# A change to a kernel

A Trainium2 kernel in raw Bass. Each change is traced through the code before it is run; then its result is given, and at the end why.

## The inputs

From the reference program:

~~~python
kernel_name = 'mk_xattn_ffn_d4_seqx_r8_3784f4'
~~~

The reference program's inputs, by name, type and shape:

~~~text
x: float32 [8, 256, 128]
ctx_1024: float32 [8, 512, 128]
fside_BxS2_0: float32 [8, 512]
mask_Bx1xSxS2_ik0: int32 [8, 1, 256, 512]
mask_BxS2_bf1: bool [8, 512]
L0_ffn_router_w: float32 [16, 128]
L0_ffn_router_b: float32 [16]
L0_ffn_w1: float32 [512, 128]
L0_ffn_b1: float32 [512]
L0_ffn_w2: float32 [128, 512]
L0_ffn_b2: float32 [128]
L1_xattn_Wv: float32 [128, 128]
L1_xattn_Wk: float32 [128, 128]
L1_xattn_Wq: float32 [128, 128]
L1_xattn_Wo: float32 [128, 128]
L1_xattn_bo: float32 [128]
L1_ffn_norm1_w: float32 [128]
L1_ffn_w1: float32 [512, 128]
L1_ffn_act_scale: float32 [1]
L1_ffn_act_bias: float32 [1]
L1_ffn_norm2_w: float32 [512]
L1_ffn_w2: float32 [128, 512]
L2_xattn_Wq: float32 [1024, 128]
L2_xattn_Wkv: float32 [2048, 128]
L2_xattn_Wout: float32 [128, 1024]
L2_xattn_b_out: float32 [128]
L2_ffn_wqkv: float32 [2, 128, 1536]
L2_ffn_q_scale: float32 [2, 64]
L2_ffn_k_scale: float32 [2, 64]
L2_ffn_wo: float32 [2, 512, 128]
L2_ffn_ln_g: float32 [2, 128]
L2_ffn_ln_b: float32 [2, 128]
L2_ffn_w1: float32 [2, 128, 682]
L2_ffn_b1: float32 [2, 682]
L2_ffn_w2: float32 [2, 341, 128]
L2_ffn_b2: float32 [2, 128]
L3_xattn_wq: float32 [128, 128]
L3_xattn_bq: float32 [128]
L3_xattn_wk: float32 [128, 128]
L3_xattn_bk: float32 [128]
L3_xattn_wv: float32 [128, 128]
L3_xattn_bv: float32 [128]
L3_xattn_wo: float32 [128, 128]
L3_xattn_bo: float32 [128]
L3_ffn_clip_x: float32 [1]
L3_ffn_clip_down: float32 [1]
L3_ffn_w_gate: float32 [352, 128]
L3_ffn_w_up: float32 [352, 128]
L3_ffn_w_down: float32 [128, 352]
~~~

## The kernel

This version passes the check below. Parts that the changes do not touch are left out, as marked.

~~~python
import numpy as np
import concourse.bass as bass
from concourse import mybir
from contextlib import ExitStack
F32 = mybir.dt.float32
BF16 = mybir.dt.bfloat16
I32 = mybir.dt.int32
U8 = mybir.dt.uint8
ACT = mybir.ActivationFunctionType
ALU = mybir.AluOpType
AX = mybir.AxisListType
P = 128
B = 8
D = 128
S = 256
KV = 512
TPB = S // P
CPB = KV // P
NT = B * TPB
PAIRS = B // 2
AHEAD = 2
HEADS = 16
# ... lines 23 to 26 left out
        self.sem = ctx.enter_context(nc.semaphore(name))
        self.before = 0
    def after(self, n):
        return self.sem, n + self.before
# ... lines 31 to 74 left out
        self.normed = sig("normed")
# ... lines 76 to 116 left out
        self.zeroed = sig("zeroed")
# ... lines 118 to 120 left out
        self.st_filled = sig("st_filled")
# ... lines 122 to 124 left out
        self.ones_ready = sig("ones_ready")
        self.ones_moved = sig("ones_moved")
# ... lines 127 to 188 left out
class Norm:
# ... lines 190 to 202 left out
        m, half = self.m, self.tiles // 2
# ... lines 204 to 212 left out
    def scale(self, dve, b, u, src):
        m = self.m
        for w, js in enumerate(self.halves):
            dve.wait_ge(*m.row_rstd.after(2 * b + w + 1))
            for j in js:
                dve.tensor_scalar(self.xn[u][:, j, :], src(j), self.mv[:, j, 0:1], self.rs[:, j:j + 1],
                                  ALU.subtract, ALU.mult).then_inc(m.normed.sem, 1)
    def pool(self, pool, b):
        m, half = self.m, self.tiles // 2
# ... lines 222 to 229 left out
def l0_cross_attention(m):
    nc, d, x, k = m.nc, m.dram, m.x, m.consts
    with ExitStack() as ctx:
        sb = lambda name, shape, dt=F32: sbuf(m, ctx, f"{name}_l0x", shape, dt)
        norm = Norm(m, ctx, NT, "l0x", buffers=1)
        ctxT = sb("ctxT", [P, (B + 1) * KV])
        rows = sb("rows", [P, (B + 1) * CPB, D])
# ... lines 237 to 240 left out
        pT = [sb(f"pT{j}", [P, CPB, P]) for j in range(TPB)]
# ... lines 242 to 244 left out
        s_ps = [psum(m, ctx, f"s_ps{j}_l0x", [P, KV]) for j in range(TPB)]
        t_ps = [psum(m, ctx, f"t_ps{j}_l0x", [P, KV]) for j in range(TPB)]
        y_ps = [psum(m, ctx, f"y_ps{u}_l0x", [P, TPB * D]) for u in range(2)]
        with nc.Block() as block:
# ... lines 249 to 259 left out
            def _(pool):
                pool.memset(xnT[:, B * S:], 0.0).then_inc(m.zeroed.sem, 1)
                norm.pool(pool, 0)
            @block.vector
            def _(dve):
                norm.vector(dve, 0, 0, lambda j: x[:, j, :])
                def find_max(b, u, j):
                    dve.wait_ge(*m.scores_ready.after(TPB * b + j + 1))
                    dve.tensor_reduce(nmax[:, u, j:j + 1], s_ps[j][:], AX.X, ALU.max, negate=True).then_inc(m.max_ready.sem, 1)
                for j in range(TPB):
                    find_max(0, 0, j)
                with dve.Fori(0, PAIRS) as i:
                    for u in range(2):
                        b = 2 * i + u
                        for j in range(TPB):
                            dve.wait_ge(*m.turned.after(TPB * b + j + 1))
                            dve.tensor_copy(pT[j][:].rearrange("p c t -> p (c t)"), t_ps[j][:]).then_inc(m.turned_copied.sem, 1)
# ... lines 277 to 288 left out
            def _(act):
# ... lines 290 to 294 left out
                act.wait_ge(*m.zeroed.after(1))
# ... lines 296 to 343 left out
def turn_all(m, pe, act, ring, first, src, dst, at0=0):
    for f in range(NT // 4):
        at = first(at0 + f)
        if pe is not None:
            pe.wait_ge(*m.normed.after(4 * f + 4))
# ... lines 349 to 355 left out
def l0_block_ffn(m):
# ... lines 357 to 361 left out
    with ExitStack() as ctx:
        sb = lambda name, shape, dt=F32: sbuf(m, ctx, f"{name}_l0f", shape, dt)
# ... lines 364 to 383 left out
        with nc.Block() as block:
# ... lines 385 to 395 left out
            def _(pool):
                pool.memset(chosenT[:], 0.0).then_inc(m.zeroed.sem, 1)
# ... lines 398 to 434 left out
            def _(act):
# ... lines 436 to 442 left out
                act.wait_ge(*m.zeroed.after(1))
# ... lines 444 to 503 left out
def head_attention(m, tag, hd, wq, wk, wv, wo, bo, bq=None, bk=None, bv=None, mask=None, key_mask=None, key_bias=None):
    nc, d, x, k = m.nc, m.dram, m.x, m.consts
    small = hd == D // HEADS
    G = 4 if small else 2
    NG = HEADS // G
# ... lines 509 to 516 left out
    masked = key_bias is None
    TURNS = B * S // 512
    DEEP, RING = (4, 2) if small else (2, 4)
# ... lines 520 to 526 left out
    after = {LAST: 2, SUMS: 3, OUT: 13} if small else {LAST: 1, SUMS: 2, OUT: 9}
# ... lines 528 to 535 left out
    assert max(after[f] for f in range(Q, V)) < UNITS - DEEP and max(after[f] for f in range(GROUP)) < UNITS - 1
    with ExitStack() as ctx:
        norm = Norm(m, ctx, NT, tag, buffers=1)
        sb = lambda name, shape, dt=F32: sbuf(m, ctx, f"{name}_{tag}", shape, dt)
# ... lines 540 to 555 left out
        pT = [sb(f"pT{n}", [P, G, CPB, S]) for n in range(2)]
        o = [sb(f"o{u}", [P, NG, S]) for u in range(2)]
        padded, first_zeros, later_zeros, zeros = [], [], [], [o[1][:], xnT[:, B * S:], nothing[:], invT[:]]
        if small:
            PAIR = HEADS // 2
            kT = [sb(f"kT{u}", [P, PAIR, KV], BF16) for u in range(2)]
# ... lines 562 to 564 left out
            parts = sb("parts", [P, 3, KV + S], BF16)
# ... lines 566 to 570 left out
            STACK = [(0, 0, 0), (8, 0, 1), (16, 1, 0), (24, 1, 1), (48, 0, 2), (56, 2, 0)]
# ... lines 572 to 598 left out
        s_ps = [psum(m, ctx, f"s_ps{n}_{tag}", [P, KV]) for n in range(DEEP)]
        t_ps = [psum(m, ctx, f"t_ps{n}_{tag}", [P, KV]) for n in range(2)]
        if not small:
            folds = s_ps + t_ps
            QUART = HEADS // 4
# ... lines 604 to 614 left out
        def unit_pT(n):
            h, j = divmod(n, TPB)
            return pT[h // G % 2][:, h % G, :, j * P:(j + 1) * P]
        cols512 = lambda f: slice(512 * f, 512 * f + 512)
        with nc.Block() as block:
            @block.sync
            def _(sp):
# ... lines 622 to 645 left out
                if small:
                    sp.wait_ge(*m.zeroed.after(NPADDED))
# ... lines 648 to 657 left out
                def stack(i, u):
                    b = 2 * i + u + 1
                    sp.wait_ge(*m.parts_split.after(2 * b + 1))
                    for w in range(2):
                        for row, _, of_k in STACK:
                            sp.dma_start(kT[1 - u][64 * w + row:64 * w + row + hd, :, :], parts[64 * w:64 * w + 64, of_k, 0:KV])\
                                .then_inc(m.stacked[1 - u].sem, 16)
                    if isinstance(i, int):
                        sp.wait_ge(*m.zeroed.after(NFIRST))
                    sp.wait_ge(*m.parts_split.after(2 * b + 2))
                    for w in range(2):
                        for row, of_q, _ in STACK:
                            sp.dma_start(q[1 - u][64 * w + row:64 * w + row + hd, w:HEADS:2, :],
                                         parts[64 * w:64 * w + 64, of_q, KV:KV + S]).then_inc(m.stacked[1 - u].sem, 16)
                if small:
                    sp.wait_ge(*m.zeroed.after(NK0))
                    stack(-1, 1)
                    sp.wait_ge(*m.zeroed.after(NFIRST + NLATER))
# ... lines 676 to 694 left out
            def _(pool):
                for t in padded + first_zeros[:1]:
                    pool.memset(t, 0.0).then_inc(m.zeroed.sem, 1)
                norm.pool(pool, 0)
                def split(i, u, side):
                    b = 2 * i + u + 1
                    src, cols = ((k_all[:], slice(0, KV)), (q_all[:, bass.ds(b * S, S)], slice(KV, KV + S)))[side]
                    at = 6 * b + 3 * side
                    nothing = zero[:, 0:cols.stop - cols.start]
                    pool.tensor_tensor(parts[:, 0, cols], src, nothing, ALU.add).then_inc(m.pool_step.sem, 1)
                    pool.wait_ge(*m.pool_step.after(at + 1))
                    pool.sem_inc(m.passed.sem, 1)
                    pool.tensor_tensor(rest[:, cols], src, parts[:, 0, cols], ALU.subtract).then_inc(m.pool_step.sem, 1)
                    pool.wait_ge(*m.pool_step.after(at + 2))
                    pool.tensor_tensor(parts[:, 1, cols], rest[:, cols], nothing, ALU.add).then_inc(m.pool_step.sem, 1)
                    pool.wait_ge(*m.pool_step.after(at + 3))
                    pool.tensor_tensor(parts[:, 2, cols], rest[:, cols], parts[:, 1, cols], ALU.subtract)\
                        .then_inc(m.parts_split.sem, 1)
                def split_inv(b):
                    part = lambda r: inv_parts[:, :, r, :]
                    heads = lambda t: t[:].rearrange("p (t h) -> p t h", h=HEADS)
# ... lines 716 to 723 left out
                if small:
                    pool.memset(first_zeros[1], 0.0).then_inc(m.zeroed.sem, 1)
                    pool.wait_ge(*m.zeroed.after(NK0))
                    pool.wait_ge(*ring.empty(*prepared(K)))
                    split(-1, 1, 0)
                    pool.memset(first_zeros[2], 0.0).then_inc(m.zeroed.sem, 1)
                    pool.wait_ge(*m.zeroed.after(NFIRST))
# ... lines 731 to 733 left out
                for t in later_zeros:
                    pool.memset(t, 0.0).then_inc(m.zeroed.sem, 1)
                pool.wait_ge(*m.zeroed.after(NFIRST + NLATER))
# ... lines 737 to 748 left out
            def _(dve):
# ... lines 750 to 766 left out
                if small:
                    for t in (v[0], v[1], pT[1]):
# ... lines 769 to 798 left out
                def convert_mask(i, u):
# ... lines 800 to 803 left out
                    else:
                        of = key_u8[:, bass.ds(b * KV, KV)].unsqueeze(1)
# ... lines 806 to 810 left out
                def maximum(i, u, n):
                    dve.wait_ge(*m.scores_ready.after(UNITS * (2 * i + u) + n + 1))
                    if n == 0:
                        dve.wait_ge(*(m.mask_ready.after(2 * i + u + 1) if masked else m.bias_moved[u].after(16 * (i + 1))))
                    dve.sem_inc(m.passed.sem, 1)
                    dve.tensor_tensor_reduce(out=minus_s[n % (2 * DEEP)][:], in0=s_ps[n % DEEP][:], in1=added(u, n), scale=-1.0, scalar=3e38,
                                             op0=ALU.add, op1=ALU.min, accum_out=nmax[:, u, n:n + 1]).then_inc(m.max_ready.sem, 1)
                if masked:
# ... lines 819 to 823 left out
                def attend(i, u, last=False):
                    b = 2 * i + u
                    for n in range(DEEP, UNITS + DEEP):
# ... lines 827 to 838 left out
                        if c == UNITS // 2 and masked:
# ... lines 840 to 849 left out
            def _(act):
                def drain(i, u, f, at, unused=False):
# ... lines 852 to 859 left out
                    if f == SUMS:
                        act.wait_ge(*ring.full(*at))
                        act.activation(invT[0:3 * HEADS, :], ring.bank(*at[1:])[0:3 * HEADS, 0:S], ACT.Copy).then_inc(ring.drains(*at[1:]), 1)
# ... lines 863 to 899 left out
                def exponential(i, u, n):
                    h, j = divmod(n, TPB)
                    act.wait_ge(*m.max_ready.after(UNITS * (2 * i + u) + n + 1))
                    act.activation(probs[n % (2 * DEEP)][:], minus_s[n % (2 * DEEP)][:], ACT.Exp, bias=nmax[:, u, n:n + 1], scale=-1.0,
# ... lines 904 to 927 left out
            def _(pe):
                def fold_bias():
                    pe.wait_ge(*m.loaded.after(16 * NLOAD))
                    pe.matmul(t_ps[0][0:1, 0:D], k["ones"][0:1, 0:1], bo_s[:], start=True, stop=False)
# ... lines 932 to 934 left out
                def group_outputs(i, u, f, at, halves=range(2)):
# ... lines 936 to 942 left out
                    for half in halves:
                        for c in range(half * CPB // 2, (half + 1) * CPB // 2):
                            for hh in range(G):
                                ins = pe.matmul(bank[W * hh:W * (hh + 1), 0:S], v[of][:, c, (G * g + hh) * W:(G * g + hh + 1) * W],
                                                pT[g % 2][:, hh, c, :], start=(c == 0), stop=(c == CPB - 1))
                    if 1 in halves:
                        ins.then_inc(ring.fills(*at[1:]), 1)
                def fill(i, u, f, at, unused=False):
# ... lines 951 to 956 left out
                    if f == SUMS:
                        pe.wait_ge(*m.inv_split.after(b + 1))
                        pe.wait_ge(*ring.free(*at))
                        for j in range(TPB):
                            ins = pe.matmul(bank[0:3 * HEADS, j * P:(j + 1) * P], inv_parts[:, j].rearrange("p r h -> p (r h)"), k["ident_bf"],
# ... lines 962 to 970 left out
                    elif f == OUT:
                        pe.wait_ge(*ring.free(*at))
                        pe.wait_ge(*ring.empty(at[0], at[1], at[2] + (order.index(OUT - 1) - order.index(OUT) if i is not PAIRS else -1)))
                        for j in range(TPB):
                            out = bank[:, j * D:(j + 1) * D]
                            pe.matmul(out, k["ones"][0:1, :], bo_s[:], start=True, stop=False)
# ... lines 977 to 998 left out
                def scores(i, u, n):
                    h, j = divmod(n, TPB)
                    out = s_ps[n % DEEP][:]
                    if small and n == 0:
                        pe.wait_ge(*m.stacked[u].after(16 * NSTACK * (i + 1)))
                    pe.matmul(out, q[u][:, h, j * P:(j + 1) * P], kT[u][:, h // 2, :] if small else ctxT[u][:], start=True, stop=True)\
# ... lines 1005 to 1008 left out
                else:
                    for n in range(4):
                        for h in range(QUART):
                            own, pair = slice(hd * (n % 2), hd * (n % 2 + 1)), n // 2 * QUART + h
                            ins = pe.matmul(folds[n][:, h * D:(h + 1) * D], wq_s[own, pair, :], wk_s[own, pair, :], start=True, stop=True)
                        ins.then_inc(m.weights_folded.sem, 1)
                for f in range(TURNS):
                    at = first(T0 + f)
                    pe.wait_ge(*m.normed.after(4 * f + 4))
# ... lines 1018 to 1040 left out
                pe.wait_ge(*m.zeroed.after(NFIRST + NLATER))
# ... lines 1042 to 1074 left out
        for s, n in ((m.loaded, 16 * NLOAD), (m.step, NSTEP), (m.ready_made, 1), (m.qk_loaded, 16 * NQK),
                     (m.zeroed, NFIRST + NLATER), (m.streamed[0], per_load * (PAIRS + 1)),
                     (m.streamed[1], per_load * (PAIRS + 1)), (m.mask_ready, B + 1 if masked else 0),
                     (m.bias_moved[0], 0 if masked else 16 * (PAIRS + 1)), (m.bias_moved[1], 0 if masked else 16 * (PAIRS + 1)),
# ... lines 1079 to 1085 left out
def pair_attention(m, tag, wq, wk, wv, wo, bo, bq=None, bk=None, bv=None, mask=None, mask_t=None, key_bias=None):
    nc, d, x, k = m.nc, m.dram, m.x, m.consts
    HD, PP = D // HEADS, HEADS // 2
    T = B * PP
    LEAD = 7
    NST, NV = 3, 2
# ... lines 1092 to 1101 stand in the diff
    for b in range(B):
        if b == 0:
            jobs += [(-100, 0, K, 0, 0), (-100, 1, XT, 0, 0), (-100, 2, Q, 0, 0)]
        elif b == 1:
            jobs += [(-LEAD, 0, XT, 1, 0), (-LEAD, 2, Q, 1, 0), (1 - LEAD, 0, K, 1, 0)]
# ... lines 1107 to 1116 left out
    with ExitStack() as ctx:
        sb = lambda name, shape, dt=F32: sbuf(m, ctx, f"{name}_{tag}", shape, dt)
# ... lines 1119 to 1121 left out
        xnT = [sb(f"xnT{u}", [P, S]) for u in range(2)]
        wq_s, wk_s, wv_s, wo_s, bo_s = sb("wq", [P, P]), sb("wk", [P, P]), sb("wv", [P, P]), sb("wo", [P, D]), sb("bo", [1, D])
        ctxT = [sb(f"ctxT{u}", [P, KV]) for u in range(3)]
# ... lines 1125 to 1131 stand in the diff
        nmax = [sb(f"nmax{u}", [P, TPB, 2, 4]) for u in range(2)]
        mrest = sb("mrest", [P, TPB, 2, 4])
        mparts = sb("mparts", [P, TPB, 2, 3, 4], BF16)
        mT = [sb(f"mT{u}", [24, S], BF16) for u in range(2)]
        pT = [sb(f"pT{u}", [P, 2, CPB, S]) for u in range(4)]
        o = [sb(f"o{u}", [P, 4, S]) for u in range(2)]
        inv = sb("inv", [P, TPB, HEADS])
# ... lines 1139 to 1141 left out
        if masked:
# ... lines 1143 to 1145 left out
            maskT_b = [sb(f"maskT_b{u}", [P, CPB, S], BF16) for u in range(2)]
        if biased:
            kb, kb_rest, kb_parts = sb("kb", [B, KV]), sb("kb_rest", [B, KV]), sb("kb_parts", [B, 3, KV], BF16)
            kb_rows = sb("kb_rows", [3 * B, KV], BF16)
        st_ps = [psum(m, ctx, f"st_ps{n}_{tag}", [P, 2, 512]) for n in range(2)]
        s_ps = [psum(m, ctx, f"s_ps{n}_{tag}", [P, KV]) for n in range(2)]
        pv_ps = psum(m, ctx, f"pv_ps_{tag}", [P, 512])
        misc = psum(m, ctx, f"misc_{tag}", [P, 512])
        NQK = 32 + (32 if bq is not None else 0) + (16 if biased else 0)
        NLOAD = 48 + (16 if bq is not None else 0)
        unit = lambda t, i: 4 * (t + LEAD) + i
# ... lines 1157 to 1166 left out
        def split_k(eng, step, at):
            split(eng, step, at, k_all[:], lambda r: parts[:, r, 0:KV], rest[:, 0:KV], zero[:], m.k_split)
        def split_q(eng, step, at):
            split(eng, step, at, q_all[:], lambda r: parts[:, r, KV:], rest[:, KV:], zero[:, 0:S], m.q_split)
        with nc.Block() as block:
            @block.sync
            def _(sp):
# ... lines 1174 to 1181 left out
                def stack_k(b):
                    sp.wait_ge(*m.k_split.after(b + 1))
                    if b >= NST:
                        sp.wait_ge(*m.st_filled.after(4 * PP * (b - NST + 1)))
                    for w in range(2):
# ... lines 1187 to 1196 stand in the diff
                load_ctx(0)
                sp.dma_start(wq_s[:], wq).then_inc(m.qk_loaded.sem, 16)
                if bq is not None:
                    for dst, src in ((bk_s, bk), (bq_s, bq)):
                        sp.dma_start(dst[:], src.rearrange("o (p n) -> (o p) n", n=1)).then_inc(m.qk_loaded.sem, 16)
                if biased:
                    sp.dma_start(kb[:], key_bias).then_inc(m.qk_loaded.sem, 16)
                if masked:
# ... lines 1205 to 1216 stand in the diff
                stack_k(0)
                load_ctx(1)
                if masked:
# ... lines 1220 to 1224 left out
                    sp.dma_start(bv_s[:], bv.rearrange("o (p n) -> (o p) n", n=1)).then_inc(m.loaded.sem, 16)
                load_ctx(2)
                if masked:
# ... lines 1228 to 1242 stand in the diff
                        if 3 <= b:
                            sp.wait_ge(*m.misc_filled.after(number[V, b - 3, 0] + 1))
                            load_ctx(b)
# ... lines 1246 to 1248 left out
                    if b < B:
                        stack_q(b)
                        if masked and b >= 2:
                            sp.wait_ge(*m.mask_ready.after(b - 1))
                            load_mask(b)
                    if b <= B:
                        move_max(b - 1, 0)
                        if masked and 2 <= b < B:
# ... lines 1257 to 1259 left out
            def _(pool):
# ... lines 1261 to 1263 left out
                def convert_mask(b):
                    pool.wait_ge(*landed(m.mask_landed, b, 16))
                    if b >= 2:
                        for n in range(2):
                            pool.wait_ge(*m.s_drained[n].after(2 * PP * (b - 1)))
                    pool.tensor_scalar(mask_b[b % 2][:], mask_i[b % 2][:], 0.0, MASKED, ALU.is_equal, ALU.mult).then_inc(m.mask_ready.sem, 1)
                def convert_mask_t(b):
                    pool.wait_ge(*landed(m.mask_t_landed, b, 16))
                    if b >= 2:
                        pool.wait_ge(*m.st_filled.after(4 * PP * (b - 1)))
                    pool.tensor_scalar(maskT_b[b % 2][:], maskT_i[b % 2][:], 0.0, MASKED, ALU.is_equal, ALU.mult)\
                        .then_inc(m.mask_t_ready.sem, 1)
                def split_keys(b):
                    pool.wait_ge(*m.misc_drained.after(number[K, b, 0] + 1))
                    pool.wait_ge(*landed(m.stack_landed, b - 1, STACKED))
                    split_k(pool, m.pool_step, 6 * (b - 1) + 3 * (b == 1))
                def split_queries(b):
                    pool.wait_ge(*m.misc_drained.after(number[Q, b, 0] + 1))
                    pool.wait_ge(*landed(m.stack_landed, b - 1, STACKED))
                    split_q(pool, m.pool_step, 6 * (b - 1) + 3 * (b != 1))
                def split_max(b, half):
# ... lines 1285 to 1287 left out
                    if n >= 1:
                        pool.wait_ge(*m.misc_filled.after(number[MX, (n - 1) // 2, (n - 1) % 2] + 1))
                    part = lambda r: mparts[:, :, :, r, :]
# ... lines 1291 to 1303 stand in the diff
                for b in range(B):
                    if b >= 2:
                        order.append((8 * b - 20.9, power, (b,)))
                    if b >= 1:
                        order.append((8 * b - 17.5 if b > 1 else -5.5, split_keys, (b,)))
                        order.append((8 * b - 14.8 if b > 1 else -6.5, split_queries, (b,)))
                        if masked:
                            order.append((8 * b - 14.7 if b > 1 else -5.4, convert_mask, (b,)))
                    if masked:
# ... lines 1313 to 1317 left out
            def _(dve):
# ... lines 1319 to 1326 left out
                def scale(b):
# ... lines 1328 to 1330 left out
                    for j in range(TPB):
                        dve.tensor_scalar(xn[b % 2][:, j, :], x[:, TPB * b + j, :], mv[:, b, j, 0:1], rs[:, b, j:j + 1],
                                          ALU.subtract, ALU.mult).then_inc(m.normed.sem, 1)
                def maximum(t, i):
                    b, p = divmod(t, PP)
# ... lines 1336 to 1340 left out
                    if masked and i == 0 and p == 0:
# ... lines 1342 to 1344 left out
                    if masked:
                        dve.tensor_tensor_reduce(out=junk[n % 2][:], in0=s_ps[n % 2][:], in1=mask_b[b % 2][:, j, :], scale=-1.0, scalar=3e38,
                                                 op0=ALU.add, op1=ALU.min, accum_out=to).then_inc(m.s_drained[n % 2].sem, 1)
                    else:
                        dve.tensor_reduce(to, s_ps[n % 2][:], AX.X, ALU.max, negate=True).then_inc(m.s_drained[n % 2].sem, 1)
                def normalise(b, j):
                    heads = misc[:].rearrange("p (h w) -> p h w", w=32)
                    dve.wait_ge(*m.misc_filled.after(number[OT, b, j] + 1))
                    dve.reciprocal(inv[:, j, :], heads[:, :, HD]).then_inc(m.sums_inverted.sem, 1)
                    dve.wait_ge(*m.sums_inverted.after(TPB * b + j + 1))
                    dve.tensor_tensor(on[:, j, :].rearrange("p (h e) -> p h e", e=HD), heads[:, :, 0:HD],
                                      inv[:, j, :].unsqueeze(2).to_broadcast([P, HEADS, HD]), ALU.mult).then_inc(m.misc_drained.sem, 1)
                def add_output(b):
                    dve.wait_ge(*m.misc_filled.after(number[OUT, b, 0] + 1))
# ... lines 1359 to 1364 stand in the diff
                scale(0)
                dve.wait_ge(*m.zeroed.after(1))
                dve.wait_ge(*m.qk_loaded.after(NQK))
                if bq is not None:
                    dve.tensor_scalar(bq_s[:], bq_s[:], SC, None, ALU.mult).then_inc(m.ready_made.sem, 1)
                if biased:
# ... lines 1371 to 1380 left out
                for t in range(-LEAD, LAST_SLOT + 1):
                    for i in range(4):
                        if t + LEAD < T:
                            maximum(t + LEAD, i)
# ... lines 1385 to 1395 left out
            @block.scalar
            def _(act):
                def exponential(t, s):
# ... lines 1399 to 1405 stand in the diff
                    act.wait_ge(*m.pv_done.after(group + 1))
                    act.activation(o[b % 2][:, g, :], pv_ps[:, 0:S], ACT.Copy).then_inc(m.pv_copied.sem, 1)
                def drain(job, b, half):
# ... lines 1409 to 1425 left out
                        else:
                            act.activation(k_all[:], misc[:], ACT.Identity, bias=bk_s[:, 0:1]).then_inc(m.misc_drained.sem, 1)
                    if job == V:
# ... lines 1429 to 1435 stand in the diff
                        n = 2 * b + half
                        if n >= 2:
                            act.wait_ge(*landed(m.max_moved, n - 2, 32))
                        act.activation(mT[n % 2][:], misc[0:24, 0:S], ACT.Copy).then_inc(m.misc_drained.sem, 1)
# ... lines 1440 to 1442 left out
                    act.wait_ge(*m.qk_loaded.after(NQK))
                drain(K, 0, 0)
# ... lines 1445 to 1453 stand in the diff
                        if i == 0 and 0 <= t - 1 < T:
                            exponential(t - 1, 1)
# ... lines 1456 to 1463 left out
            def _(pe):
                def fill(job, b, half):
# ... lines 1466 to 1468 left out
                    if job == XT:
                        pe.wait_ge(*m.normed.after(TPB * (b + 1)))
# ... lines 1471 to 1486 left out
                    if job == MX:
                        pe.wait_ge(*m.max_split.after(2 * b + half + 1))
                        for j in range(TPB):
                            ins = pe.matmul(misc[0:24, j * P:(j + 1) * P], mparts[:, j].rearrange("p w r n -> p (w r n)"), k["ident_bf"],
# ... lines 1491 to 1498 left out
                    if job == OUT:
                        if bv is not None and b == 0:
                            pe.wait_ge(*m.turned_copied.after(1))
                        for j in range(TPB):
                            out = misc[:, j * D:(j + 1) * D]
# ... lines 1504 to 1526 stand in the diff
                    n = 4 * t + i
                    if p == 0 and i == 0:
# ... lines 1529 to 1536 stand in the diff
                    pe.wait_ge(*m.exp_done.after(2 * (2 * group + 1) + c // 2 + 1))
                    if c == 0:
# ... lines 1539 to 1542 left out
                    for hh in range(4):
                        ins = pe.matmul(pv_ps[32 * hh:32 * hh + 32, 0:S], v[b % NV][:, c, (4 * g + hh) * 32:(4 * g + hh + 1) * 32],
                                        pT[(2 * group + hh // 2) % 4][:, hh % 2, c, :], start=(c == 0), stop=(c == CPB - 1))
# ... lines 1546 to 1550 left out
                if bv is not None:
                    pe.wait_ge(*m.loaded.after(NLOAD))
                    pe.matmul(pv_ps[0:1, 0:D], k["ones"][0:1, 0:1], bo_s[:], start=True, stop=False)
                    pe.matmul(pv_ps[0:1, 0:D], bv_s[:], wo_s[:], start=False, stop=True).then_inc(m.turned.sem, 1)
                    pe.wait_ge(*m.turned_copied.after(1))
                for t in range(-LEAD, LAST_SLOT + 1):
                    for i in range(4):
# ... lines 1558 to 1566 stand in the diff
                            outputs((t - 2) // 2, 2 * (t % 2) + i // 2)
# ... lines 1568 to 1574 stand in the diff
                     (m.s_filled[0], 2 * T), (m.s_filled[1], 2 * T), (m.s_drained[0], 2 * T), (m.s_drained[1], 2 * T),
                     (m.st_filled, 4 * T), (m.exp_done, 2 * T), (m.pv_done, T // 2), (m.pv_copied, T // 2),
                     (m.misc_filled, len(jobs)), (m.misc_drained, len(jobs)), (m.sums_inverted, NT), (m.ready_made, int(bq is not None)),
# ... lines 1578 to 1581 left out
        for n, s in enumerate(m.stack_landed):
            s.before += STACKED * len(range(n, B, NST))
        if masked:
# ... lines 1585 to 1598 left out
def l1_bit_ffn(m):
# ... lines 1600 to 1605 left out
    with ExitStack() as ctx:
        sb = lambda name, shape, dt=F32: sbuf(m, ctx, f"{name}_l1f", shape, dt)
# ... lines 1608 to 1634 left out
        with nc.Block() as block:
# ... lines 1636 to 1656 left out
            def _(dve):
# ... lines 1658 to 1673 left out
                def quantise(s, n, at, tiles, rows, src, weight, r, dst, summed, width):
                    dve.tensor_tensor(r[:, rows, :], src[:, rows, :], weight[:].unsqueeze(1).to_broadcast([P, tiles, width]), ALU.mult)\
# ... lines 1676 to 1694 left out
                def round_rows(s, at, tiles, tile, r, dst, rows):
                    for j in range(tiles):
                        row = r[:, tile(j), :]
                        dve.tensor_scalar(row, row, qs[s][:, tile(j)], MAGIC, ALU.mult, ALU.add).then_inc(m.step.sem, 1)
                    dve.wait_ge(*m.step.after(at + tiles))
                    dve.tensor_scalar(dst[:, rows, :], r[:, rows, :], MAGIC, QMAX, ALU.subtract, ALU.min).then_inc(m.x_quantised.sem, 1)
                dve.wait_ge(*m.normed.after(NT))
                quantise(0, 1, SETUP, NT, slice(0, NT), xn, n1w, xr, xq, NT, D)
                round_rows(0, SETUP + 6, NT, lambda j: slice(j, j + 1), xr, xq, slice(0, NT))
                def quantise_hidden(i):
                    at = SETUP + 6 + NT + ROW_STEPS * i
                    rows = slice(0, TS) if isinstance(i, int) and i == 0 else bass.ds(TS * i, TS)
# ... lines 1707 to 1719 left out
            def _(act):
                for j in range(NT):
                    act.wait_ge(*m.normed.after(j + 1))
# ... lines 1723 to 1754 left out
            def _(pe):
                pe.wait_ge(*m.ready_made.after(1))
                pe.matmul(w_ps[:], k["ones"], wsum[:], start=True, stop=True).then_inc(m.max_spread.sem, 1)
                pe.wait_ge(*m.x_quantised.after(1))
                for u in range(2):
                    for j in range(NT // 2):
                        ins = pe.transpose(t_ps[u][:].bitcast(BF16)[:, j * P:(j + 1) * P], xq[:, u * NT // 2 + j, :], k["ident_bf"])
# ... lines 1762 to 1770 left out
                def output(i):
                    pe.wait_ge(*m.x_quantised.after(i + 2))
                    for u in range(2):
                        pe.wait_ge(*m.turned_copied.after(2 * i + u + 1))
                        for j in range(2):
                            for c in range(HC):
                                ins = pe.transpose(t_ps[u][:].bitcast(BF16)[:, (j * HC + c) * P:(j * HC + c + 1) * P],
                                                   hq[:, bass.ds(TS * i + 2 * u + j, 1), c * P:(c + 1) * P].rearrange("p t n -> p (t n)"),
                                                   k["ident_bf"])
# ... lines 1780 to 1800 left out
    half, tiles = D // 2, NT // 2
# ... lines 1802 to 1814 left out
def local_attention(m, layer):
    nc, d, x, k = m.nc, m.dram, m.x, m.consts
    NH, HD = 8, 64
    INNER = NH * HD
    NG = NH // 2
    BAND = 3 * P
    TILES = (slice(0, P), slice(P, BAND))
    DEEP, RING = 2, 4
# ... lines 1823 to 1831 left out
    after = {QK: 1, QK + 1: 1, QK + 2: 2, QK + 3: 2, LAST: 1, SUMS: 2, TURN: 1, TURN + 1: 3, TURN + 2: 3, TURN + 3: 4, SPREAD: 5,
             SPREAD + 1: 5, V: 4, V + 1: 6, OUT: 6}
# ... lines 1834 to 1840 left out
    with ExitStack() as ctx:
        sb = lambda name, shape, dt=F32: sbuf(m, ctx, f"{name}_l2a{layer}", shape, dt)
        wqkv = sb("wqkv", [P, 3 * INNER])
        wo = sb("wo", [P, NG, D])
        scales = sb("scales", [P, 2, HD])
        ta, tb = sb("ta", [P, 2, TPB, HD]), sb("tb", [P, 2, TPB, HD])
# ... lines 1847 to 1849 left out
        qk = sb("qk", [P, TPB, 2, NH, HD])
# ... lines 1851 to 1853 left out
        own, other = sb("own", [P, TPB, 2, NH, HD]), sb("other", [P, TPB, 2, NH, HD])
        q = [sb(f"q{u}", [P, NH, S]) for u in range(2)]
        kT = [sb(f"kT{u}", [P, NG, S]) for u in range(2)]
# ... lines 1857 to 1860 left out
        inv_parts = sb("inv_parts", [P, TPB, 3, HEADS], BF16)
# ... lines 1862 to 1864 left out
        pT = [sb(f"pT{n}", [P, 2, 3, P]) for n in range(2)]
# ... lines 1866 to 1868 left out
        s_ps = [psum(m, ctx, f"s_ps{n}_l2a{layer}", [P, 512]) for n in range(DEEP)]
# ... lines 1870 to 1877 left out
        def other_half(eng, j, w):
            for hf in range(2):
                to, of = slice(32 * hf, 32 * hf + 32), slice(32 - 32 * hf, 64 - 32 * hf)
                eng.tensor_tensor(other[:, j, w, :, to], qk[:, j, w, :, of], tb[:, w, j, to].unsqueeze(1).to_broadcast([P, NH, 32]),
                                  ALU.mult).then_inc(m.rotated.sem, 1)
        with nc.Block() as block:
# ... lines 1884 to 1892 left out
            def _(pool):
                zeros = [hT[:, B * S:], o[1][:], nothing[:], inv_parts[:], invT[:]] + [t[:] for t in q]
                for t in zeros:
                    pool.memset(t, 0.0).then_inc(m.zeroed.sem, 1)
                pool.memset(sums[:, 1], 1.0).then_inc(m.zeroed.sem, 1)
                pool.wait_ge(*m.ready_made.after(6))
                pool.sem_inc(m.passed.sem, 1)
                pool.wait_ge(*m.zeroed.after(8))
# ... lines 1901 to 1912 left out
                def rotate(b, at):
# ... lines 1914 to 1920 left out
                    for j in range(TPB):
                        cols = slice(j * 2 * NH, (j + 1) * 2 * NH)
# ... lines 1923 to 1937 left out
            def _(dve):
                shift_tokens(m, None, dve, None, ring, first, hb)
                dve.wait_ge(*m.loaded.after(64))
                for w, (a, bb) in enumerate((("rot_qa", "rot_qb"), ("rot_ka", "rot_kb"))):
                    sc = lambda lo, n: scales[:, w, lo:lo + n].unsqueeze(1).to_broadcast([P, TPB, n])
                    fa = k[a].rearrange("p (t e) -> p t e", e=HD)
                    fb = k[bb].rearrange("p (t e) -> p t e", e=HD)
                    dve.tensor_tensor(ta[:, w], fa, sc(0, HD), ALU.mult).then_inc(m.ready_made.sem, 1)
# ... lines 1946 to 1949 left out
                dve.memset(pT[(NG - 1) % 2][:], 0.0).then_inc(m.ready_made.sem, 1)
                dve.wait_ge(*m.zeroed.after(8))
                dve.sem_inc(m.passed.sem, 1)
                def sum_squares(b, j):
                    dve.wait_ge(*m.h_squared.after(TPB * b + j + 1))
                    dve.tensor_reduce(ss[:, j, :], sq[:, j].rearrange("p (h e) -> p h e", e=HD), AX.X, ALU.add)\
# ... lines 1956 to 1958 left out
                def own_part(b, j, at):
# ... lines 1960 to 1964 left out
                    dve.tensor_tensor(own[:, j], qk[:, j], ta[:, :, j, :].unsqueeze(2).to_broadcast([P, 2, NH, HD]), ALU.mult)\
                        .then_inc(m.step.sem, 1)
                def normalise(b, j):
# ... lines 1968 to 1978 left out
                    dve.tensor_tensor(heads, heads, rn[:, j * 2 * NH:(j + 1) * 2 * NH].unsqueeze(2).to_broadcast([P, 2 * NH, HD]),
                                      ALU.mult).then_inc(m.normed.sem, 1)
# ... lines 1981 to 2006 left out
                def maxima(i, u, n):
                    dve.wait_ge(*m.scores_ready.after(NH * (2 * i + u) + n + 1))
                    dve.sem_inc(m.passed.sem, 1)
                    for j, cols in enumerate(TILES):
                        dve.tensor_tensor_reduce(out=minus_s[n % (2 * DEEP)][:, cols], in0=s_ps[n % DEEP][:, cols], in1=k["band"][:, cols],
# ... lines 2012 to 2015 left out
                def attend(i, u, left=2):
                    b = 2 * i + u
                    at = lambda f: turn(i, u, f)
                    for n in range(DEEP, NH + DEEP):
# ... lines 2020 to 2025 left out
                        dve.tensor_copy(pT[c // 2 % 2][:, c % 2].rearrange("p c t -> p (c t)"), t_ps[c % 2][:, 0:BAND])\
# ... lines 2027 to 2046 left out
            def _(act):
# ... lines 2048 to 2052 left out
                def drain(i, u, f, at, unused=False):
# ... lines 2054 to 2062 left out
                    if TURN <= f < V and (f - TURN) % 2 == 0:
                        cols = slice((f - TURN) // 2 * P, ((f - TURN) // 2 + 1) * P)
# ... lines 2065 to 2067 left out
                        act.activation(q[1 - u][HD:P, 1:NH:2, cols], bank[HD:P], ACT.Copy).then_inc(ring.drains(*at[1:]), 1)
# ... lines 2069 to 2076 left out
                    if f == SUMS:
                        act.wait_ge(*ring.full(*at))
                        act.activation(invT[0:3 * HEADS, :], ring.bank(*at[1:])[0:3 * HEADS, 0:S], ACT.Copy).then_inc(ring.drains(*at[1:]), 1)
# ... lines 2080 to 2087 left out
                act.wait_ge(*m.zeroed.after(8))
# ... lines 2089 to 2126 left out
            def _(pe):
# ... lines 2128 to 2140 left out
                pe.wait_ge(*m.zeroed.after(8))
                def fill(i, u, f, at, prepares=None, unused=False):
# ... lines 2143 to 2155 left out
                    elif f < V:
                        j, w = divmod(f - TURN, 2)
                        pe.wait_ge(*m.normed.after(TPB * (b + 1) + j + 1))
# ... lines 2159 to 2245 left out
def gelu_ffn(m, layer):
# ... lines 2247 to 2252 left out
    with ExitStack() as ctx:
        sb = lambda name, shape, dt=F32: sbuf(m, ctx, f"{name}_l2f{layer}", shape, dt)
# ... lines 2255 to 2273 left out
        with nc.Block() as block:
# ... lines 2275 to 2334 left out
            def _(pe):
                shift_tokens(m, pe, None, None, ring, first, hb)
                for f in range(TURNS):
                    at = first(SHIFTS + f)
                    pe.wait_ge(*m.normed.after(4 * f + 4))
# ... lines 2340 to 2370 left out
def l2_local_transformer(m):
    nc, x = m.nc, m.x
    with ExitStack() as ctx:
        norm = Norm(m, ctx, NT, "l2t", buffers=1, dummies=TPB)
        y, m.y_padded = norm.xn[0], norm.padded[0]
        with nc.Block() as block:
# ... lines 2377 to 2380 left out
            def _(dve):
                norm.vector(dve, 0, 0, lambda j: x[:, j, :])
                dve.memset(m.y_padded[:, 0:TPB, :], 0.0).then_inc(m.zeroed.sem, 1)
                dve.wait_ge(*m.normed.after(NT))
                dve.wait_ge(*m.zeroed.after(1))
# ... lines 2386 to 2398 left out
def l3_quantised_ffn(m):
# ... lines 2400 to 2407 left out
    with ExitStack() as ctx:
        sb = lambda name, shape, dt=F32: sbuf(m, ctx, f"{name}_l3f", shape, dt)
# ... lines 2410 to 2428 left out
        with nc.Block() as block:
# ... lines 2430 to 2444 left out
            def _(dve):
# ... lines 2446 to 2487 left out
                dve.wait_ge(*m.normed.after(NT))
# ... lines 2489 to 2512 left out
                with dve.Fori(0, NB // 2) as i:
                    for u in range(2):
                        n = 2 * i + u
                        dve.wait_ge(*m.pv_done.after(n + 1))
                        dve.tensor_tensor(part[u][:], y_ps[u][:].rearrange("p (t d) -> p t d", d=D),
                                          dB[:].unsqueeze(1).to_broadcast([P, TB, D]), ALU.mult).then_inc(m.pv_copied.sem, 1)
# ... lines 2519 to 2639 left out
    half = np.arange(0, 64, 2, dtype=f)
# ... lines 2641 to 2699 left out
~~~

## The check

Each version is built for the chip and then run in the instruction-level simulator with its race detector on. The run must end, and the outputs must be finite and agree with the reference within bounds. A version can fail by a data race, a semaphore race, a deadlock, NaN or inf, wrong values, a read of memory that it has not written, or a refusal by the build. The simulator fills memory that was never written with NaN and refuses most reads of bytes that still belong to an earlier tile.

## Change 1, to the kernel above

~~~diff
--- before.py
+++ after.py
@@ -1092,10 +1092,11 @@
     biased, masked = key_bias is not None, mask is not None
     MASKED = -1e20
     STACK = [(0, 0, 0), (8, 0, 1), (16, 1, 0), (24, 1, 1), (32, 0, 2), (40, 2, 0)]
-    R1 = 48 + (3 if biased else 0)
-    R2 = R1 + 3
-    STACKED = 16 * (4 * len(STACK) + (2 if biased else 0))
-    ONES_MOVED = 16 * 2 * NST * (2 if biased else 1)
+    R0 = 48 + (3 if biased else 0)
+    R1 = 112
+    R2 = R1 + 6
+    STACKED = 16 * (4 * len(STACK) + (1 if biased else 0))
+    ONES_MOVED = 16 * NST * (3 if biased else 2)
     SC = HD ** -0.5
     XT, Q, K, V, MX, OT, ONT, OUT = range(8)
     jobs = []
@@ -1125,7 +1126,8 @@
         q_all, k_all = sb("q_all", [P, S]), sb("k_all", [P, KV])
         rest, parts, zero = sb("rest", [P, KV + S]), sb("parts", [P, 3, KV + S], BF16), sb("zero", [P, KV])
         kT = [sb(f"kT{u}", [P, PP, KV], BF16) for u in range(NST)]
-        q = [sb(f"q{u}", [P, PP, S], BF16) for u in range(NST)]
+        q = [sb(f"q{u}", [P, HEADS, S], BF16) for u in range(NST)]
+        nil = sb("nil", [16, KV], BF16)
         ones = sb("ones", [8, KV], BF16)
         v = [sb(f"v{u}", [P, CPB, HEADS * 32]) for u in range(NV)]
         junk = [sb(f"junk{u}", [P, KV]) for u in range(2)]
@@ -1187,10 +1189,10 @@
                         for row, _, of_k in STACK:
                             sp.dma_start(kT[b % NST][64 * w + row:64 * w + row + HD, :, :], parts[64 * w:64 * w + 64, of_k, 0:KV])\
                                 .then_inc(m.stack_landed[b % NST].sem, 16)
-                    for w in range(2 if biased else 0):
+                    if biased:
                         if b == 0:
                             sp.wait_ge(*m.bias_moved[0].after(16))
-                        sp.dma_start(kT[b % NST][64 * w + 48:64 * w + 51, :, :],
+                        sp.dma_start(kT[b % NST][48:51, :, :],
                                      kb_rows[3 * b:3 * b + 3, :].unsqueeze(1).to_broadcast([3, PP, KV]))\
                             .then_inc(m.stack_landed[b % NST].sem, 16)
                 sp.dma_start(wk_s[:], wk).then_inc(m.qk_loaded.sem, 16)
@@ -1205,12 +1207,12 @@
                     load_mask(0)
                 sp.wait_ge(*m.ones_ready.after(1))
                 for n in range(NST):
-                    for w in range(2):
-                        sp.dma_start(kT[n][64 * w + R1:64 * w + R2, :, :], ones[0:3, :].unsqueeze(1).to_broadcast([3, PP, KV]))\
-                            .then_inc(m.ones_moved.sem, 16)
-                        if biased:
-                            sp.dma_start(q[n][64 * w + 48:64 * w + 51, :, :], ones[0:3, 0:S].unsqueeze(1).to_broadcast([3, PP, S]))\
-                                .then_inc(m.ones_moved.sem, 16)
+                    sp.dma_start(kT[n][R1:R2, :, :], ones[0:6, :].unsqueeze(1).to_broadcast([6, PP, KV])).then_inc(m.ones_moved.sem, 16)
+                    sp.dma_start(kT[n][R0:64, :, :], nil[0:64 - R0, :].unsqueeze(1).to_broadcast([64 - R0, PP, KV]))\
+                        .then_inc(m.ones_moved.sem, 16)
+                    if biased:
+                        sp.wait_ge(*m.zeroed.after(2 + n))
+                        sp.dma_start(q[n][48:51, :, :], ones[0:3, 0:S].unsqueeze(1).to_broadcast([3, HEADS, S])).then_inc(m.ones_moved.sem, 16)
                 if biased:
                     sp.wait_ge(*m.bias_split.after(1))
                     sp.dma_start(kb_rows[:], kb_parts[:]).then_inc(m.bias_moved[0].sem, 16)
@@ -1228,15 +1230,16 @@
                     load_mask_t(1)
                 def stack_q(b):
                     sp.wait_ge(*m.q_split.after(b + 1))
+                    sp.wait_ge(*m.zeroed.after(1 + NST))
                     for w in range(2):
                         for row, of_q, _ in STACK:
-                            sp.dma_start(q[b % NST][64 * w + row:64 * w + row + HD, :, :], parts[64 * w:64 * w + 64, of_q, KV:])\
+                            sp.dma_start(q[b % NST][64 * w + row:64 * w + row + HD, w:HEADS:2, :], parts[64 * w:64 * w + 64, of_q, KV:])\
                                 .then_inc(m.stack_landed[b % NST].sem, 16)
                 def move_max(b, half):
                     n = 2 * b + half
                     sp.wait_ge(*m.misc_drained.after(number[MX, b, half] + 1))
                     for w in range(2):
-                        sp.dma_start(q[b % NST][64 * w + R1:64 * w + R2, 4 * half:4 * half + 4, :], mT[n % 2][12 * w:12 * w + 12, :])\
+                        sp.dma_start(q[b % NST][R1 + 3 * w:R1 + 3 * w + 3, 8 * half + w:8 * half + 8:2, :], mT[n % 2][12 * w:12 * w + 12, :])\
                             .then_inc(m.max_moved[n % 2].sem, 16)
                 for b in range(1, B + 2):
                     if b < B:
@@ -1291,13 +1294,16 @@
                     nothing = zero[:, 0:TPB * 8].rearrange("p (t w n) -> p t w n", t=TPB, w=2)
                     split(pool, m.inv_step, 3 * n, nmax[n % 2][:], part, mrest[:], nothing, m.max_split)
                 pool.memset(zero[:], 0.0).then_inc(m.zeroed.sem, 1)
+                pool.memset(q[0][:], 0.0).then_inc(m.zeroed.sem, 1)
                 power(0)
                 if masked:
                     convert_mask(0)
                 power(1)
+                for n in range(1, NST):
+                    pool.memset(q[n][:], 0.0).then_inc(m.zeroed.sem, 1)
                 for u in range(NV):
                     pool.memset(v[u][:], 0.0).then_inc(m.zeroed.sem, 1)
-                pool.wait_ge(*m.zeroed.after(1 + NV))
+                pool.wait_ge(*m.zeroed.after(1 + NST + NV))
                 for u in range(NV):
                     pool.memset(v[u][:].rearrange("p c (h w) -> p (c h) w", w=32)[:, :, HD:HD + 1], 1.0).then_inc(m.zeroed.sem, 1)
                 order = []
@@ -1359,6 +1365,7 @@
                     rows = x[:, TPB * b:TPB * (b + 1), :]
                     dve.tensor_tensor(rows, misc[:, 0:S].rearrange("p (t e) -> p t e", e=D), rows, ALU.add).then_inc(m.misc_drained.sem, 1)
                 moments(0)
+                dve.memset(nil[:], 0.0)
                 dve.memset(ones[:], 1.0).then_inc(m.ones_ready.sem, 1)
                 moments(1)
                 done = 0
@@ -1399,7 +1406,8 @@
                     act.wait_ge(*m.st_filled.after(4 * t + 2 * s + 2))
                     if t >= 4 and s == 0:
                         act.wait_ge(*m.pv_done.after((t - 4) // 2 + 1))
-                    act.activation(pT[t % 4][:, :, 2 * s:2 * s + 2, :].rearrange("p w c t -> p w (c t)"), st_ps[s][:], ACT.Exp)\
+                    act.activation(pT[t % 4][:, :, 2 * s:2 * s + 2, :].rearrange("p w c t -> p c w t"),
+                                   st_ps[s][:].rearrange("p c (w t) -> p c w t", w=2), ACT.Exp)\
                         .then_inc(m.exp_done.sem, 1)
                 def copy_outputs(group):
                     b, g = divmod(group, 4)
@@ -1429,7 +1437,7 @@
                         if b >= NV:
                             act.wait_ge(*m.pv_done.after(4 * (b - NV + 1)))
                         else:
-                            act.wait_ge(*m.zeroed.after(1 + 2 * NV))
+                            act.wait_ge(*m.zeroed.after(1 + NST + 2 * NV))
                         act.activation(v[b % NV][:].rearrange("p c (h w) -> p (c h) w", w=32)[:, :, 0:HD],
                                        misc[:].rearrange("p (n e) -> p n e", e=HD), ACT.Copy).then_inc(m.misc_drained.sem, 1)
                     if job == MX:
@@ -1445,9 +1453,10 @@
                 drain(XT, 0, 0)
                 drain(Q, 0, 0)
                 act.wait_ge(*m.q_split.after(1))
+                act.wait_ge(*m.zeroed.after(2))
                 for w in range(2):
                     for row, of_q, _ in STACK:
-                        act.dma_start(q[0][64 * w + row:64 * w + row + HD, :, :], parts[64 * w:64 * w + 64, of_q, KV:])\
+                        act.dma_start(q[0][64 * w + row:64 * w + row + HD, w:HEADS:2, :], parts[64 * w:64 * w + 64, of_q, KV:])\
                             .then_inc(m.stack_landed[0].sem, 16)
                 for t in range(-LEAD, LAST_SLOT + 1):
                     for i in range(4):
@@ -1504,23 +1513,21 @@
                             pe.matmul(out, k["ones"][0:1, :], bo_s[:], start=True, stop=False)
                             ins = pe.matmul(out, onT[:, j * P:(j + 1) * P], wo_s[:], start=False, stop=True)
                     ins.then_inc(m.misc_filled.sem, 1)
-                def transposed_scores(t, s, w):
+                def transposed_scores(t, s, e):
                     b, p = divmod(t, PP)
+                    c = 2 * s + e
                     if 2 * t + s - 1 > 0:
                         pe.wait_ge(*m.exp_done.after(2 * t + s - 1))
                     if masked:
                         if p == 0 and s == 0:
                             pe.wait_ge(*m.mask_t_ready.after(b + 1))
-                        pe.matmul(st_ps[s][:, w, :], k["ident_bf"], maskT_b[b % 2][:, 2 * s:2 * s + 2, :].rearrange("p c t -> p (c t)"),
-                                  start=True, stop=False)
+                        pe.matmul(st_ps[s][:, e, :].rearrange("p (w t) -> p w t", w=2), k["ident_bf"],
+                                  maskT_b[b % 2][:, c:c + 1, :].to_broadcast([P, 2, S]), start=True, stop=False)
                     if s == 0 and p % 4 == 0:
                         pe.wait_ge(*landed(m.max_moved, 2 * b + p // 4, 32))
-                    rows = slice(64 * w, 64 * w + R2)
-                    for e in range(2):
-                        c = 2 * s + e
-                        ins = pe.matmul(st_ps[s][:, w, e * S:(e + 1) * S], kT[b % NST][rows, p, c * P:(c + 1) * P], q[b % NST][rows, p, :],
-                                        start=not masked, stop=not masked or e == 1)
-                    ins.then_inc(m.st_filled.sem, 1)
+                    pe.matmul(st_ps[s][:, e, :], kT[b % NST][0:R2, p, c * P:(c + 1) * P],
+                              q[b % NST][0:R2, 2 * p:2 * p + 2, :].rearrange("p w t -> p (w t)"), start=not masked, stop=True)\
+                        .then_inc(m.st_filled.sem, 1)
                 def scores(t, i):
                     b, p = divmod(t, PP)
                     j, w = divmod(i, 2)
@@ -1529,8 +1536,7 @@
                         pe.wait_ge(*landed(m.stack_landed, b, STACKED))
                     if n >= 2:
                         pe.wait_ge(*m.s_drained[n % 2].after(n // 2))
-                    rows = slice(64 * w, 64 * w + R1)
-                    pe.matmul(s_ps[n % 2][:], q[b % NST][rows, p, j * P:(j + 1) * P], kT[b % NST][rows, p, :], start=True, stop=True)\
+                    pe.matmul(s_ps[n % 2][:], q[b % NST][0:R1, 2 * p + w, j * P:(j + 1) * P], kT[b % NST][0:R1, p, :], start=True, stop=True)\
                         .then_inc(m.s_filled[n % 2].sem, 1)
                 def outputs(group, c):
                     b, g = divmod(group, 4)
@@ -1558,9 +1564,9 @@
                         if 0 <= t < T:
                             if t == 0 and i == 0:
                                 pe.wait_ge(*m.ones_moved.after(ONES_MOVED))
-                            transposed_scores(t, i // 2, 1 - i % 2)
+                            transposed_scores(t, i // 2, i % 2)
                         if t + LEAD < T:
-                            if biased and t == -LEAD and i == 0:
+                            if t == -LEAD and i == 0:
                                 pe.wait_ge(*m.ones_moved.after(ONES_MOVED))
                             scores(t + LEAD, i)
                         if i % 2 and t >= 2 and (t - 2) // 2 < T // 2:
@@ -1568,7 +1574,7 @@
                         for job, b, half in filled_at.get((t, i), []):
                             fill(job, b, half)
         for s, n in ((m.loaded, NLOAD), (m.qk_loaded, NQK), (m.row_stats, NT), (m.row_moments, NT), (m.var_eps, B), (m.row_rstd, B),
-                     (m.normed, NT), (m.ones_ready, 1), (m.ones_moved, ONES_MOVED), (m.zeroed, 1 + 2 * NV),
+                     (m.normed, NT), (m.ones_ready, 1), (m.ones_moved, ONES_MOVED), (m.zeroed, 1 + NST + 2 * NV),
                      (m.step, 6 + 3 * biased), (m.pool_step, 6 * (B - 1)), (m.k_split, B), (m.q_split, B), (m.bias_split, int(biased)), (m.bias_moved[0], 16 * biased),
                      (m.inv_step, 6 * B), (m.max_split, 2 * B), (m.max_moved[0], 32 * B), (m.max_moved[1], 32 * B),
                      (m.mask_ready, B if masked else 0), (m.mask_t_ready, B if masked else 0),
~~~

### Trace

1. The hunks in order.
 - Constants: `R0 = 48 or 51`, `R1 = 112`, `R2 = 118`; `STACKED` and `ONES_MOVED` are recounted.
 - Tiles: `q` becomes `[P, HEADS, S]`; `nil` `[16, KV]` is new.
 - `stack_k`: the bias goes to rows 48:51 once.
 - Setup DMAs: ones to `kT` rows 112:118, `nil` to rows R0:64, ones to `q` 48:51 if biased, after `zeroed`.
 - `stack_q`, `move_max`: destinations step heads by 2; a `zeroed` wait is added.
 - Pool: memsets of `q[0..2]`, with a renumbered wait.
 - DVE: `dve.memset(nil[:], 0.0)` before the `ones` memset.
 - ACT: `exponential` is permuted, the V wait is renumbered, and a wait plus new destinations go to the first `q` DMAs.
 - PE: `transposed_scores` and `scores` contract rows 0:118 and 0:112; the `ones_moved` wait is unconditional.
 - Tail: the `zeroed` total is 1 + NST + 2*NV.

2. Semaphore totals. With NST = 3, each `n` of the setup loop issues two DMAs, or three if biased, so `ONES_MOVED = 16 * 3 * 2 = 96` or `16 * 3 * 3 = 144`. That matches. For `stack_landed`, one batch has 2*6 key DMAs and 2*6 query DMAs, 24 in all and 25 with the bias; `16 * (4*6 + 1)` is 400 and 384 without bias. It matches. `zeroed` runs zero 1, q[0] 2, q[1] 3, q[2] 4, v[0] and v[1] 5 and 6, unit columns 7 and 8. The waits are 2 (ACT), 2+n = 2, 3, 4 (SP, biased), 4 (`stack_q`), 6 (pool) and 8 (V drain); the total is 8. All increments come from one engine, so no wait can be met by another increment. These counts close.

3. Who writes every row the wide matmuls read? For `kT[b % 3]`: rows 0..47 are stack w=0 (last row start 40, plus 8), 48..50 the bias if present, R0..63 `nil`, 64..111 stack w=1, and 112..117 ones. `nil[0:64 - R0]` is 16 or 13 rows of a 16-row tile, and `ones[0:6]` is 6 of 8. `scores` reads 0:112 and `transposed_scores` 0:118, so rows 118..127 are unread. PE waits for `ones_moved` at `t == -LEAD and i == 0`, before its first `scores`, in both variants. No unwritten row is read.

4. The same for `q`. The memset covers all 128 partitions and 16 heads. For batch 0, ACT waits `zeroed.after(2)`, then its DMAs increment `stack_landed[0]`, on which `scores` waits; the zeros are therefore ordered before PE. For batches 1 and 2, SP waits for 4 inside `stack_q` before its DMAs. Is `move_max(0, 0)` ordered after the memset? In trip b = 1 `stack_q(1)` stands before it on SP. The biased ones DMA waits on the very memset of its tile, and its rows 48:51 meet neither stacks nor maxima. Nothing later overwrites the zero rows, since each reuse of a slot rewrites the same rows and head parity.

5. Values. Head h = 2p+w holds query parts only in rows 64w..64w+47; the other 48 rows are zero, so the pair's other keys add zero times a finite number. For p = 0, w = 1: `q[0:112, 1, ...]` has rows 64..111 against `kT[64:112, 0, :]`, the keys of head 1. Bias rows 48..50 are ones in all 16 heads, against the bias, giving it once. Maxima: `8*half + w : 8*half + 8 : 2` is 0,2,4,6 for w=0 and 1,3,5,7 for w=1, four heads each, from `mT[12*w:12*w+12]`, three parts by four pairs. Rows 112..114 serve even heads and 115..117 odd ones, with zeros in the others, against all-ones rows of `kT`. Each head gets only its own maximum.

6. DMA shapes. The `q` stack takes 64 source partitions of 256 elements and a destination `[8, 8, 256]`, with dim 0 one row per partition and heads stepping two; only dim 0 changes partitions at the destination. `move_max` is 12 by 256 into `[3, 4, 256]`. Element counts agree (16384 and 3072), and the last dim is contiguous.

7. `transposed_scores`. Each call writes `st_ps[s][:, e, :]`, 512 fp32, which is one 2 KiB bank. The moving operand is two heads of 256, hence 512 columns; the stationary one is 118 rows by 128 columns. When masked, the mask matmul has `start=True`, with chunk `c = 2*s + e` repeated over the two heads, and covers the whole bank; the score matmul has `start=False, stop=True` and adds. Unmasked, the score matmul starts the group itself. The Trainium skill limits a matmul to one bank and says the flagged first matmul clears that bank's bits; both fit.

8. Does `exponential` follow the new layout? PSUM is now (c, w, t). The output view is `p c w t` of `pT[t % 4][:, :, 2s:2s+2, :]`, shape [128, 2, 2, 256], and the input is [128, 2, 2, 256] from `p c (w t)`. Head w, chunk 2s+c lands where `outputs` reads `pT[...][:, hh % 2, c, :]`. Three free dims fit the four step/count pairs of an operand. `st_filled` still rises once per call: t = 0, s = 0 waits 2, s = 1 waits 4; the last, t = 63, s = 1, waits 256 = 4T. PE reuse waits for 2t+s-1: for t = 1, s = 0 that is 1, the exp of (0, 0). Closed.

9. Reuse of slots. `stack_k(3)` waits `st_filled.after(32)`, the end of batch 0 on PE, which follows batch 0's `scores`. `stack_q(3)` has no such wait of its own; the lines before it in the loop (1246 to 1248) are left out. The diff adds neither a reader beyond batch b nor an earlier write, so this order is not altered. Maxima rows 112..117 are outside what `scores` reads, so `move_max` beside later `scores` does not clash.

10. Deadlock? SP's biased waits need q[2]'s memset, which follows `power(1)` on pool. That needs `moments(1)`, which DVE issues right after `ones_ready`, before anything SP has still to send. If masked, `convert_mask(0)` needs `load_mask(0)`, issued before the ones loop. ACT needs only the second pool memset. No cycle.

11. `nil` carries no increment. SP waits for `ones_ready`, set by the next DVE instruction. Does that cover the `nil` write? The Trainium skill says the VectorE queue is strict FIFO and that the next op does not start until the pipe empties, but also that this DRAIN is not a data-visibility fence and that an instruction which is not held starts earlier. Its measured stale cases concern a following reader on the same engine. Here `ones` is a 512-element memset of the same form behind another of 512, through one in-order pipe, and the reader is a DMA that waits for the later memset's completion. The earlier stream's last write then lies before the later one's. This is likely ordered but remains the weakest edge, a possible race and not a certain one.

12. Space: `q` grows by 3 * 4096 bytes and `nil` adds 1024, 13 KiB in all. Several tile lines are left out, so no total can be formed; the printed large tiles (kT 24, q 24, pT 32, v 16 KiB) leave much of 208 KiB.

13. Weighing: counts, rows, layouts and waits agree for both variants. The riskiest new access is the DMA of `nil` into `kT` rows R0:64, ordered by `sp.wait_ge(*m.ones_ready.after(1))` through the DVE's in-order queue. If anything fails, a race there comes first. The forecast is that the version passes.

Verdict before the run: it passes the check (chance of passing: 77 in 100).

### Result

The version passed the check. It also gave the right result on a Trainium2 chip.

## Why change 1 passed

A near version produced NaN or inf:

~~~text
NonfiniteError: dt.float32@st_ps0_l3x_set:[[1024, 128], [1, 1024]]_acted has 26896 nonfinite elements, 20.52001953125%
~~~

From that version to this one:

~~~diff
--- before.py
+++ after.py
@@ -1096,6 +1096,6 @@
     R1 = 112
     R2 = R1 + 6
-    STACKED = 16 * (4 * len(STACK) + (2 if biased else 0))
-    ONES_MOVED = 16 * NST * (4 if biased else 2)
+    STACKED = 16 * (4 * len(STACK) + (1 if biased else 0))
+    ONES_MOVED = 16 * NST * (3 if biased else 2)
     SC = HD ** -0.5
     XT, Q, K, V, MX, OT, ONT, OUT = range(8)
@@ -1190,8 +1190,8 @@
                             sp.dma_start(kT[b % NST][64 * w + row:64 * w + row + HD, :, :], parts[64 * w:64 * w + 64, of_k, 0:KV])\
                                 .then_inc(m.stack_landed[b % NST].sem, 16)
-                    for w in range(2 if biased else 0):
+                    if biased:
                         if b == 0:
                             sp.wait_ge(*m.bias_moved[0].after(16))
-                        sp.dma_start(kT[b % NST][64 * w + 48:64 * w + 51, :, :],
+                        sp.dma_start(kT[b % NST][48:51, :, :],
                                      kb_rows[3 * b:3 * b + 3, :].unsqueeze(1).to_broadcast([3, PP, KV]))\
                             .then_inc(m.stack_landed[b % NST].sem, 16)
@@ -1213,7 +1213,5 @@
                     if biased:
                         sp.wait_ge(*m.zeroed.after(2 + n))
-                    for w in range(2 if biased else 0):
-                        sp.dma_start(q[n][64 * w + 48:64 * w + 51, w:HEADS:2, :], ones[0:3, 0:S].unsqueeze(1).to_broadcast([3, PP, S]))\
-                            .then_inc(m.ones_moved.sem, 16)
+                        sp.dma_start(q[n][48:51, :, :], ones[0:3, 0:S].unsqueeze(1).to_broadcast([3, HEADS, S])).then_inc(m.ones_moved.sem, 16)
                 if biased:
                     sp.wait_ge(*m.bias_split.after(1))
~~~

The tight place is `kT` rows 112:118. `R1 = 112` and `R2 = R1 + 6` make them the ones rows that multiply the maxima which `move_max` puts in `q`: rows 112:115 for even heads, 115:118 for odd. In this version no later write touches them. The bias goes once to `kT[b % NST][48:51, :, :]`, and `q[n][48:51, :, :]` holds ones for all 16 heads. This follows from the code's indices.

The near version kept `kT[b % NST][64 * w + 48:64 * w + 51, :, :]`. For w = 1 that is 112:115, so each biased `stack_k` wrote the bias over three of the rows meant for ones. Even heads then got maximum parts times bias instead of the subtraction. Odd heads still met their bias there in `transposed_scores`, through the ones in `q` at 112:115, but `scores` contracts only 0:112, so their maxima were taken without it.

The message names `st_ps0_l3x_set` with `_acted`: likely the exp output of `st_ps[0]`, with 26896 of 131072 elements nonfinite, as unbounded exponents would give. The bias values are not printed, so each head parity's share is unknown. The DMA totals in the near version are consistent with its own extra DMAs, so the wait counts were not the fault.

The trace in hindsight. The forecast was right. Steps 3 and 5 decided it: the row map of `kT` and the bias "giving it once". That is where the near version broke, although step 13 named the `nil` DMA as riskiest.

Step 10 is false in "ACT needs only the second pool memset": the V drain also waits `act.wait_ge(*m.zeroed.after(1 + NST + 2 * NV))`, which is 8. Pool reaches 8 without that drain in the printed lines, so no cycle follows. Step 2's list of `zeroed` waits is incomplete: it omits the printed `dve.wait_ge(*m.zeroed.after(1))`, which the memset of `zero` meets.

Step 10's account of `power(1)` and step 9's slot reuse rested on left-out lines. The pass settles the space sum of step 12 and, for the simulator, the `nil` order of step 11 and the reuse of step 9. The chip gave the right result; one such run does not prove that order.

To carry over. When two partition halves of a stacked matmul operand are merged into one contraction, recompute every `64 * w + offset` write and check that none lands on rows given a new role, such as the ones rows at 112:118 here.
